# A change to a kernel

A Trainium2 kernel in raw Bass. Each change is traced through the code before it is run; then its result is given, and at the end why.

## The inputs

From the reference program:

~~~python
kernel_name = 'mk_adaln_d2_jaxref_r8_429ca6'
~~~

The reference program's inputs, by name, type and shape:

~~~text
L0_attn_x: float32 [32, 256, 128]
L0_attn_w_q: float32 [128, 128]
L0_attn_w_k: float32 [128, 128]
L0_attn_w_v: float32 [128, 128]
L0_attn_g_q: float32 [8]
L0_attn_g_k: float32 [8]
L0_attn_w_o: float32 [128, 128]
L0_attn_b_o: float32 [128]
L0_attn_gamma: float32 [128]
L0_attn_beta: float32 [128]
L0_ffn_controller: float32 [128, 32, 4]
L0_ffn_f1: float32 [128, 32, 4, 32]
L0_ffn_bias: float32 [32, 4, 32]
L0_ffn_f2: float32 [32, 4, 32, 128]
L0_c: float32 [32, 128]
L0_wmod: float32 [128, 768]
L1_attn_Wq: float32 [128, 128]
L1_attn_bq: float32 [128]
L1_attn_Wk: float32 [128, 128]
L1_attn_bk: float32 [128]
L1_attn_Wv: float32 [128, 128]
L1_attn_bv: float32 [128]
L1_attn_Wo: float32 [128, 128]
L1_attn_bo: float32 [128]
L1_ffn_w1_w: float32 [512, 128]
L1_ffn_w1_s: float32 [512]
L1_ffn_w2_w: float32 [512, 128]
L1_ffn_w2_s: float32 [512]
L1_ffn_h1_w: float32 [512, 512]
L1_ffn_h1_s: float32 [512]
L1_ffn_h2_w: float32 [512, 512]
L1_ffn_h2_s: float32 [512]
L1_ffn_w3_w: float32 [128, 512]
L1_ffn_w3_s: float32 [128]
L1_c: float32 [32, 128]
L1_wmod: float32 [128, 768]
~~~

## The kernel

This version passes the check below. Parts that the changes do not touch are left out, as marked.

~~~python
from contextlib import ExitStack
import numpy as np
import concourse.bass as bass
from concourse import mybir
F32 = mybir.dt.float32
F32R = mybir.dt.float32r
F16 = mybir.dt.float16
BF16 = mybir.dt.bfloat16
I32 = mybir.dt.int32
ALU = mybir.AluOpType
ACT = mybir.ActivationFunctionType
AX = mybir.AxisListType
P = 128
B = 32
T = 256
D = 128
TT = T // P
H = 16
HD = D // H
G = 4
MOD = 6 * D
LN_EPS = 1e-5
CHUNKS = 8
UNIT = 257
UNIT_PAD = 260
# ... lines 26 to 29 left out
SPLIT_SCALE = 64.0
COLLAPSE, SHARPNESS = 0.27, 15.0
# ... lines 32 to 40 left out
def wait(eng, sem, n):
    if isinstance(n, int) and n <= 0:
        return
    eng.wait_ge(sem, n)
# ... lines 45 to 55 left out
def score_bound(nc, ctx, dram, sbuf, psum):
    def sem(name):
        return dram["semaphores"].enter_context(nc.semaphore("s1_" + name))
    def sb(name, shape, dt=F32):
        return ctx.enter_context(nc.sbuf_tensor("s1_" + name, shape, dt))
    modcol, ident, wqk, bqk, small = (sbuf[k] for k in ("modcol", "ident", "wqk1", "bqk1", "small_scores"))
# ... lines 62 to 100 left out
def setup_phase(nc, ctx, dram, sbuf, psum, attention):
    def sem(name):
        return dram["semaphores"].enter_context(nc.semaphore(name))
# ... lines 104 to 125 left out
    with nc.Block() as block:
# ... lines 127 to 180 left out
        def _(dve):
# ... lines 182 to 189 left out
            def part(layer, which):
                return mod_ps[:, layer, which * D:(which + 1) * D]
            gates = ((0, GA), (0, GB), (1, GA))
# ... lines 193 to 228 left out
def attention_0(nc, ctx, dram, sbuf, psum, following):
# ... lines 230 to 234 left out
    def sb(name, shape, dt=F32):
        return ctx.enter_context(nc.sbuf_tensor("a0_" + name, shape, dt))
# ... lines 237 to 244 stand in the diff
    by_gate, wg = sb("by_gate", [P, 2, D]), sb("wg", [P, 2, H])
    stats1, stats2 = sb("stats1", [P, TT, 6]), sb("stats2", [P, TT, 6])
# ... lines 247 to 250 left out
    hT, xnT = [sb(f"hT{i}", [P, T]) for i in range(2)], sb("xnT", [P, T])
# ... lines 252 to 259 stand in the diff
    gT, oT = sb("gT", [P, T]), sb("oT", [P, T])
    unread, ones16 = sb("unread", [P, 1]), sb("ones16", [P, 2], F16)
    SC = [psum[:, 1024 * i:1024 * (i + 1)] for i in range(2)]
    PO = psum[:, 2048:2048 + UNIT]
# ... lines 264 to 270 stand in the diff
    scaled_done, h_done = sem("scaled"), sem("h")
# ... lines 272 to 278 stand in the diff
    scores_ready, probs_ready, heads_done = map(sem, ("scores_ready", "probs_ready", "heads_done"))
    gT_done, oT_done, wo_done, projected, x_biased, x_done = map(
        sem, ("gT", "oT", "wo_gated", "projected", "x_biased", "x_done"))
# ... lines 282 to 294 left out
    def there(b):
        return not isinstance(b, int) or 0 <= b < B
# ... lines 297 to 303 stand in the diff
        wait(sp, mod_norm_loaded, n * 16)
# ... lines 305 to 309 left out
    def rstd(pool, n, moments, vareps, out, moments_done, vareps_done, out_done, used):
        wait(pool, out_done, n)
        pool.wait_ge(moments_done, n + 1)
        nc.gpsimd.tensor_tensor(vareps[:, :], moments[:, :, 1], eps[:, 0:TT], ALU.add).then_inc(vareps_done, 1)
        pool.wait_ge(vareps_done, n + 1)
        wait(pool, used, n)
        nc.gpsimd.tensor_tensor(out[:, :], vareps[:, :], minus_half[:, 0:TT], ALU.pow).then_inc(out_done, 1)
    def modulate(pool, n, p):
# ... lines 318 to 320 left out
        nc.gpsimd.tensor_tensor(scaled[:, :, :], xhat[:, :, :],
                                mod_norm[p][:, 0:1, :].broadcast_to([P, TT, D]), ALU.mult).then_inc(scaled_done, 1)
        pool.wait_ge(scaled_done, n + 1)
        wait(pool, turned, n)
        nc.gpsimd.tensor_tensor(h[:, :, :], scaled[:, :, :],
                                mod_norm[p][:, 1:2, :].broadcast_to([P, TT, D]), ALU.add).then_inc(h_done, 1)
    def norm_1(pool, n):
        rstd(pool, n, moments1, vareps1, rstd1, moments1_done, vareps1_done, rstd1_done, xhat_done)
    def norm_2(pool, n):
        rstd(pool, n, moments2, vareps2, rstd2, moments2_done, vareps2_done, rstd2_done, xn_done)
# ... lines 331 to 346 left out
    def stats_1(dve, n):
# ... lines 348 to 354 left out
    def norm_1a(dve, n):
        moments_of(dve, n, stats1, moments1, stats1_done, moments1_done, xhat_done)
    def norm_1b(dve, n):
        wait(dve, scaled_done, n)
        standardise(dve, n, lambda t: tile(n, t)[:, 0, :], xhat, moments1, rstd1, rstd1_done, xhat_done)
# ... lines 360 to 366 left out
    def norm_2b(dve, n):
        wait(dve, turned, n)
        standardise(dve, n, lambda t: h[:, t, :], xn, moments2, rstd2, rstd2_done, xn_done)
    bound_squares, bound_sums, bound_reduces, sbuf["bound"] = score_bound(nc, ctx, dram, sbuf, psum)
    def part(p, i):
        return stack[p][:, :, :, i, :].rearrange("p k h d -> p (k h) d")
    def normed():
        return qkn[:, :, :, :].rearrange("p k t (h d) -> p (k t h) d", d=HD)
    def run():
        with nc.Block() as block:
# ... lines 377 to 399 left out
            def _(pe):
# ... lines 401 to 407 stand in the diff
                    last.then_inc(turned, 1)
                def project_qk(n):
                    pe.wait_ge(xnT_done, n + 1)
                    wait(pe, qkn_done, n)
                    for t in range(TT):
# ... lines 413 to 420 stand in the diff
                                                    wg[:, :, :].rearrange("p k h -> p (k h)"), start=True, stop=True)
                    if there(b + 1):
                        for t in range(TT):
                            last = nc.tensor.matmul(PV[:, t * D:(t + 1) * D], hT[1 - p][:, t * P:(t + 1) * P], wv[:, :], start=True, stop=True)
# ... lines 425 to 432 stand in the diff
                                                       stack[p][:, 1, t * H + G * g:t * H + G * (g + 1), :, :].rearrange("p h s d -> p (h s d)"),
# ... lines 434 to 453 stand in the diff
                    if c == 0:
                        pe.wait_ge(kT_done, b + 1)
                        pe.wait_ge(qT_done, b + 1)
                    wait(pe, probs_ready, b * CHUNKS + (c - 1))
                    for kb in range(TT):
                        for r in range(2):
                            rows = slice(32 * (r0 + r), 32 * (r0 + r) + 32)
                            last = nc.tensor.matmul(SC[c % 2][:, (TT * r + kb) * T:(TT * r + kb + 1) * T],
                                                    kT[p][rows, g, kb * P:(kb + 1) * P], qT[p][rows, g, :], start=True, stop=True)
                    last.then_inc(scores_ready, 1)
                def heads(b, p, g):
                    if g == 0:
                        wait(pe, oT_done, b)
                        pe.wait_ge(values_done, b + 1)
                    pe.wait_ge(probs_ready, b * CHUNKS + (2 * g + 2))
# ... lines 469 to 481 stand in the diff
                    last.then_inc(projected, 1)
# ... lines 483 to 517 stand in the diff
                def square(n):
                    act.wait_ge(qk_psum, n + 1)
# ... lines 520 to 558 stand in the diff
                def gate_out(n, p):
                    pool.wait_ge(mod_gate_loaded[p], n * 8 + (16 - 8 * p))
                    wait(pool, projected, n - 1)
                    nc.gpsimd.tensor_tensor(wo_gated[p][:, :], wo[:, :], mod_gate[p][:, 0, :], ALU.mult).then_inc(wo_done, 1)
                    pool.wait_ge(xhat_done, n + 1)
                    nc.gpsimd.tensor_tensor(tiles(n), tiles(n), mod_gate[p][:, 1:2, :].broadcast_to([P, TT, D]),
                                            ALU.add).then_inc(x_biased, 1)
                def pair_up(dst, src):
                    return nc.gpsimd.tensor_tensor(dst, src, ones16[:, 0:1].unsqueeze(2).unsqueeze(3).broadcast_to([P, TT * H, 2, HD]), ALU.mult)
                def double_queries(n, p):
# ... lines 569 to 583 stand in the diff
                nc.gpsimd.memset(ones16[:, :], 1.0).then_inc(ones_set, 1)
                pool.wait_ge(ones_set, 1)
# ... lines 586 to 595 stand in the diff
                    wait(dve, newton, n * RSQRT_STEPS)
                    nc.vector.tensor_reduce(norm2[:, :], squares[:, :, :], AX.X, ALU.add).then_inc(norm2_done, 1)
                def newton_step(n, k):
                    if k == 1:
                        dve.wait_ge(norm2_done, n + 1)
                        ins = nc.vector.tensor_scalar(norm2c[:, :], norm2[:, :], NORM_FLOOR, (RSQRT_LEAD * SPLIT_SCALE) ** -2, ALU.max, ALU.mult)
# ... lines 602 to 621 left out
                    if k == 9:
                        wait(dve, gate_in_done, n)
# ... lines 624 to 626 left out
                def scale(n):
                    dve.wait_ge(newton, n * RSQRT_STEPS + RSQRT_STEPS)
                    wait(dve, lo_done, n)
                    nc.vector.tensor_tensor(qkn[:, :, :, :].rearrange("p k t (h d) -> p t k h d", d=HD),
# ... lines 631 to 641 stand in the diff
                def double_keys(n, p):
                    dve.wait_ge(lo_done, n + 1)
                    nc.vector.tensor_copy(stack[p][:, 1, :, 2:4, :], stack[p][:, 1, :, 0:2, :]).then_inc(key_stacked, 1)
                def logits_out(n):
                    dve.wait_ge(vl_psum, n + 1)
                    wait(dve, gate_in_done, n)
                    nc.vector.tensor_copy(logits[:, :], PL).then_inc(logits_done, 1)
# ... lines 649 to 655 stand in the diff
                                            rnorm[:, :].rearrange("p (a g r) -> p a r g", a=2 * TT, r=G), ALU.mult).then_inc(gate_in_done, 1)
                def values(n, p):
                    dve.wait_ge(vl_psum, n + 2)
                    dve.wait_ge(gates_done, n + 1)
                    wait(dve, heads_done, n * G - G)
                    nc.vector.tensor_tensor(vdiag[p], PV.rearrange("p (a r d) -> p a r d", r=G, d=HD),
                                            gate_k[:, :].rearrange("p (a r) -> p a r", r=G).unsqueeze(3).broadcast_to([P, TT * G, G, HD]),
                                            ALU.mult).then_inc(values_done, 1)
                def keys_out(n, p):
                    dve.wait_ge(kstack_psum, n + 1)
                    wait(dve, scores_ready, n * CHUNKS - CHUNKS)
                    nc.vector.tensor_copy(kT[p][:, :, :].rearrange("p g k -> p (g k)"), PT16).then_inc(kT_done, 1)
# ... lines 668 to 674 stand in the diff
                    wait(dve, projected, n)
                    nc.vector.scalar_tensor_tensor(out=oT[:, :], in0=PO[:, 0:T], scalar=PO[:, T:UNIT], in1=gT[:, :],
                                                   op0=ALU.add, op1=ALU.mult).then_inc(oT_done, 1)
# ... lines 678 to 713 stand in the diff
                    if ahead:
                        stats_2(dve, b + 3, 1)
# ... lines 716 to 736 stand in the diff
                        bound_squares(dve)
# ... lines 738 to 751 left out
    return run, {"load": load, "norm_1": norm_1, "modulate": modulate, "norm_2": norm_2, "stats_1": stats_1, "norm_1a": norm_1a,
                 "norm_1b": norm_1b, "stats_2": stats_2, "norm_2a": norm_2a, "norm_2b": norm_2b}
# ... lines 754 to 756 left out
CB_ = 8
# ... lines 758 to 763 left out
def experts_opening(nc, ctx, dram, sbuf):
    def sem(name):
        return dram["semaphores"].enter_context(nc.semaphore("e_" + name))
    def sb(name, shape, dt=F32):
        return ctx.enter_context(nc.sbuf_tensor("e_" + name, shape, dt))
    X, minus_half, eps = (sbuf[k] for k in ("X", "minus_half", "eps"))
# ... lines 770 to 783 left out
    def root(pool, n):
        wait(pool, moments_done, n + 1)
        nc.gpsimd.tensor_tensor(vareps[:, :], moments[:, :, 1], eps[:, 0:TT], ALU.add).then_inc(vareps_done, 1)
# ... lines 787 to 817 left out
def experts_0(nc, ctx, dram, sbuf, psum, opening, following):
    def sem(name):
        return dram["semaphores"].enter_context(nc.semaphore("e_" + name))
    def sb(name, shape, dt=F32):
        return ctx.enter_context(nc.sbuf_tensor("e_" + name, shape, dt))
    X, ident, minus_half, eps = (sbuf[k] for k in ("X", "ident", "minus_half", "eps"))
    ctrl, f1, f2, bias, tie, first_row, piece0 = sbuf["experts"]
    gates = sb("gates", [P, CB_, D])
# ... lines 826 to 844 left out
    bank = [psum[:, 512 * i:512 * (i + 1)] for i in range(8)]
# ... lines 846 to 851 left out
    turned, turned_done, logits_psum, best_done, takenT_done = map(
        sem, ("turned", "turned_done", "logits_psum", "best", "takenT"))
    sent_done, inner_psum, inner_done, relued_done = map(sem, ("sent", "inner_psum", "inner", "relued"))
    given_psum, given_dve, given_act = map(sem, ("given_psum", "given_dve", "given_act"))
    turned_back, givenT_dve, givenT_act, out_psum, delta_done, x_done = map(
# ... lines 857 to 877 left out
    with nc.Block() as block:
# ... lines 879 to 898 left out
        def _(pe):
            def turn(i):
# ... lines 901 to 1056 left out
        def turned_out(eng, copy, done, m, q):
            wait(eng, turned_back, m * TB_ + (q + 1))
            wait(eng, out_psum, m * CB_ + (q // TT - 1))
            copy(givenT[q % 4][:, :, :].rearrange("p g d -> p (g d)"), B_TURN[q % 2]).then_inc(done, 1)
        @block.scalar
        def _(act):
            def front_out(i):
# ... lines 1064 to 1066 left out
                part = slice(0 if front(i) else T, 2 * T if front(i - 1) else T)
# ... lines 1068 to 1118 left out
        def _(pool):
            def residual(n):
                wait(pool, delta_done, n + 1)
                nc.gpsimd.tensor_tensor(tiles(n), tiles(n), delta[n % 2][:, :, :], ALU.add).then_inc(x_done, 1)
# ... lines 1123 to 1237 left out
    def sb(name, shape, dt=F32):
        if name not in sbuf["a1"]:
            sbuf["a1"][name] = ctx.enter_context(nc.sbuf_tensor("a1_" + name, shape, dt))
        return sbuf["a1"][name]
    X, ident, minus_half, eps, modcol = (sbuf[k] for k in ("X", "ident", "minus_half", "eps", "modcol"))
# ... lines 1243 to 1246 left out
    xhat, hT = sb("xhat", [P, TT, D]), [sb(f"hT{i}", [P, T]) for i in range(2)]
# ... lines 1248 to 1251 left out
    qT = [sb(f"qT{i}", [P, G, T], F32R) for i in range(2)]
    kT = [sb(f"kT{i}", [P, G, T], F32R) for i in range(2)]
    probs = sb("probs", [P, 4, 2, TT, T])
# ... lines 1255 to 1258 left out
    PT, PQ = psum[:, 2560:3072], psum[:, 3072:3584]
# ... lines 1260 to 1263 left out
    turned, hT_done, qk_psum, qk_done, v_psum, values_done = map(sem, ("turned", "hT", "qk_psum", "qk", "v_psum", "values"))
    by_cos_done, rope_products, rope_done, hi_done, stacks_done = map(sem, ("by_cos", "rope_products", "rope", "hi", "stacks"))
    stacks_psum, even_out, odd_out = map(sem, ("stacks_psum", "even_out", "odd_out"))
    scores_ready, probs_ready, heads_done = map(sem, ("scores_ready", "probs_ready", "heads_done"))
    sums_done, sums_turned, recip_done, heads_tok_done = map(sem, ("sums", "sums_turned", "recip", "heads_tok"))
    heads_turned, oT_done, projected, delta_done, x_biased, x_done = map(
        sem, ("heads_turned", "oT", "projected", "delta", "x_biased", "x_done"))
# ... lines 1271 to 1308 left out
        def turn(n):
            pe.wait_ge(xhat_done, n + 1)
            wait(pe, values_done, n - 1)
            for t in range(TT):
                last = nc.tensor.transpose(PT[:, t * P:(t + 1) * P], xhat[:, t, :], ident[:, :])
            last.then_inc(turned, 1)
        def project_qk(n, p):
            pe.wait_ge(hT_done, n + 1)
            wait(pe, odd_out, n * 2)
            for t in range(TT):
                last = nc.tensor.matmul(PQ[:, t * 2 * D:(t + 1) * 2 * D], hT[p][:, t * P:(t + 1) * P], wqk[:, :], start=True, stop=True)
            last.then_inc(qk_psum, 1)
# ... lines 1321 to 1401 left out
        def project_out(n):
            pe.wait_ge(oT_done, n + 1)
            for t in range(TT):
                last = nc.tensor.matmul(PP[:, T + t * D:T + (t + 1) * D], oT[:, t * P:(t + 1) * P], wo[:, :], start=True, stop=True)
            last.then_inc(projected, 1)
# ... lines 1407 to 1534 left out
        def turned_out(n, p):
            dve.wait_ge(turned, n + 1)
            wait(dve, qk_psum, n - 1)
            wait(dve, v_psum, n - 1)
            nc.vector.tensor_scalar(hT[p][:, :], PT[:, 0:T], mod(0, n), mod(1, n), ALU.mult, ALU.add).then_inc(hT_done, 1)
# ... lines 1540 to 1689 left out
    def sb(name, shape, dt=F32):
        sbuf["a1"][name] = ctx.enter_context(nc.sbuf_tensor("a1_" + name, shape, dt))
        return sbuf["a1"][name]
    X, ident, ident16, minus_half, eps, modcol = (sbuf[k] for k in ("X", "ident", "ident16", "minus_half", "eps", "modcol"))
    wqk, bqk, rope = (sbuf[k] for k in ("wqk1", "bqk1", "rope"))
    stats, moments, vareps, rstd = sb("stats", [P, TT, 6]), sb("moments", [P, TT, 2]), sb("vareps", [P, TT]), sb("rstd", [P, TT])
    xhat, hT = sb("xhat", [P, TT, D]), [sb("hT0", [P, T])]
# ... lines 1697 to 1701 left out
    PT, PQ = psum[:, 2560:3072], psum[:, 3072:3584]
    stats_done, moments_done, vareps_done, rstd_done, xhat_done = map(sem, ("stats", "moments", "vareps", "rstd", "xhat"))
    turned, hT_done, qk_psum, qk_done, v_psum, values_done = map(sem, ("turned", "hT", "qk_psum", "qk", "v_psum", "values"))
    by_cos_done, rope_products, rope_done, hi_done, stacks_done = map(sem, ("by_cos", "rope_products", "rope", "hi", "stacks"))
    kstack_psum, qstack_psum, kT_done, qT_done = map(sem, ("kstack_psum", "qstack_psum", "kT", "qT"))
# ... lines 1707 to 1712 left out
    def turn(pe, n):
        pe.wait_ge(xhat_done, n + 1)
        wait(pe, values_done, n - 1)
        wait(pe, qT_done, n - 1)
        for t in range(TT):
            last = nc.tensor.transpose(PT[:, t * P:(t + 1) * P], xhat[:, t, :], ident[:, :])
        last.then_inc(turned, 1)
    def project_qk(pe, n, p):
        pe.wait_ge(hT_done, n + 1)
        wait(pe, kT_done, n - 1)
        for t in range(TT):
            last = nc.tensor.matmul(PQ[:, t * 2 * D:(t + 1) * 2 * D], hT[p][:, t * P:(t + 1) * P], wqk[:, :], start=True, stop=True)
        last.then_inc(qk_psum, 1)
# ... lines 1726 to 1755 left out
    def turned_out(dve, n, p):
        dve.wait_ge(turned, n + 1)
        wait(dve, qk_psum, n - 1)
        wait(dve, v_psum, n - 1)
        nc.vector.tensor_scalar(hT[p][:, :], PT[:, 0:T], mod(0, n), mod(1, n), ALU.mult, ALU.add).then_inc(hT_done, 1)
# ... lines 1761 to 1792 left out
def attention_1_bounded(nc, ctx, dram, sbuf, psum, ffn_opening, opening):
# ... lines 1794 to 1800 left out
    def sb(name, shape, dt=F32):
        if name not in sbuf["a1"]:
            sbuf["a1"][name] = ctx.enter_context(nc.sbuf_tensor("a1_" + name, shape, dt))
        return sbuf["a1"][name]
    X, ident, ident16 = (sbuf[k] for k in ("X", "ident", "ident16"))
# ... lines 1806 to 1808 left out
    hT, qstack, kstack = opening["hT"], opening["qstack"], opening["kstack"]
# ... lines 1810 to 1812 left out
    qT = [sb(f"qT16_{i}", [P, G, T], F16) for i in range(2)]
    kT = [sb(f"kT16_{i}", [P, G, T], F16) for i in range(2)]
    probs = sb("probs", [P, 4, 2, TT, T])
# ... lines 1816 to 1818 left out
    PT, PQ = psum[:, 2560:3072], psum[:, 3072:3584]
    PV = PT[:, T:2 * T]
    PP = psum[:, 3584:4096]
    PT16, PQ16 = PT.bitcast(F16), PQ.bitcast(F16)
    mod_gate_loaded = [sem(f"mod_gate_loaded{i}") for i in range(2)]
    xhat_done, hT_done, qk_done, v_psum, values_done, stacks_done = map(sem, ("xhat", "hT", "qk", "v_psum", "values", "stacks"))
    zeroed, ones_done = map(sem, ("zeroed", "ones"))
    kstack_psum, qstack_psum, kT_done, qT_done = map(sem, ("kstack_psum", "qstack_psum", "kT", "qT"))
    scores_ready, probs_ready, heads_done = map(sem, ("scores_ready", "probs_ready", "heads_done"))
    sums_done, sums_turned, recip_done, heads_tok_done = map(sem, ("sums", "sums_turned", "recip", "heads_tok"))
    heads_turned, oT_done, wo_done, projected, x_biased, x_done = map(
        sem, ("heads_turned", "oT", "wo_gated", "projected", "x_biased", "x_done"))
# ... lines 1831 to 1839 left out
    def there(b):
        return not isinstance(b, int) or 0 <= b < B
# ... lines 1842 to 1871 left out
        def turn_queries(n, p):
            pe.wait_ge(values_done, n + 1)
            for t in range(TT):
                for g in range(G):
                    src = qstack[p][:, t * H + G * g:t * H + G * (g + 1), :, :].rearrange("p h s d -> p (h s d)")
                    last = nc.tensor.transpose(PT16[:, g * T + t * P:g * T + (t + 1) * P], src, ident16[:, :])
            last.then_inc(qstack_psum, 1)
# ... lines 1879 to 1915 left out
        def project_out(n, p):
            pe.wait_ge(oT_done, n + 1)
            pe.wait_ge(wo_done, n + 1)
            for t in range(TT):
                last = nc.tensor.matmul(PP[:, T + t * D:T + (t + 1) * D], oT[:, t * P:(t + 1) * P], wo_gated[p][:, :], start=True, stop=True)
            last.then_inc(projected, 1)
# ... lines 1922 to 1960 left out
    def scalar(act):
# ... lines 1962 to 1970 left out
        def prob(b, c):
            act.wait_ge(scores_ready, b * CHUNKS + (c + 1))
            wait(act, heads_done, b * G + (c // 2 - 1))
            nc.scalar.activation(probs[:, c % 4, :, :, :].rearrange("p r k q -> p (r k q)"), SC[c % 2], ACT.Exp,
                                 scale=float(np.float32(1.0) / np.sqrt(np.float32(HD))) / SPLIT_SCALE ** 2).then_inc(probs_ready, 1)
# ... lines 1976 to 2016 left out
    def vector(dve):
        def values(n, p):
# ... lines 2019 to 2031 left out
        def queries_out(n, p):
            dve.wait_ge(qstack_psum, n + 1)
            wait(dve, scores_ready, n * CHUNKS - CHUNKS)
            nc.vector.tensor_copy(qT[p][:, :, :].rearrange("p g k -> p (g k)"), PT16).then_inc(qT_done, 1)
# ... lines 2036 to 2048 left out
        def residual(n):
            dve.wait_ge(projected, n + 1)
            dve.wait_ge(x_biased, n + 1)
            nc.vector.tensor_tensor(tiles(n), tiles(n), PP[:, T:2 * T].rearrange("p (t d) -> p t d", t=TT), ALU.add).then_inc(x_done, 1)
# ... lines 2053 to 2117 left out
def ffn_1_opening(nc, ctx, dram, sbuf, psum):
# ... lines 2119 to 2121 left out
    def sb(name, shape, dt=F32):
        sbuf["ffn"][name] = ctx.enter_context(nc.sbuf_tensor("ffn_" + name, shape, dt))
        return sbuf["ffn"][name]
    X, ident, minus_half, eps, modcol = (sbuf[k] for k in ("X", "ident", "minus_half", "eps", "modcol"))
# ... lines 2126 to 2129 left out
    stats_done, moments_done, vareps_done, rstd_done, xhat_done, turned = map(
        sem, ("stats", "moments", "vareps", "rstd", "xhat", "turned"))
    full_done, hi_done, lo_done, psum_done = map(sem, ("full0", "hi0", "lo0", "psum0"))
# ... lines 2133 to 2167 left out
    def turn(pe, n):
        pe.wait_ge(xhat_done, n + 1)
        wait(pe, full_done, n)
        for t in range(FTT):
            last = nc.tensor.transpose(turned_psum[:, t * P:(t + 1) * P], xhat[:, t, :], ident[:, :])
        last.then_inc(turned, 1)
# ... lines 2174 to 2204 left out
def ffn_1(nc, ctx, dram, sbuf, psum, split, opening):
# ... lines 2206 to 2210 left out
    def sb(name, shape, dt=F32):
        if name not in sbuf["ffn"]:
            sbuf["ffn"][name] = ctx.enter_context(nc.sbuf_tensor("ffn_" + name, shape, dt))
        return sbuf["ffn"][name]
    X, ident = sbuf["X"], sbuf["ident"]
# ... lines 2216 to 2222 left out
    bank = [psum[:, 512 * i:512 * (i + 1)] for i in range(8)]
    full_done = [sem(f"full{i}") for i in range(4)]
    hi_done, lo_done = [sem(f"hi{i}") for i in range(4)], [sem(f"lo{i}") for i in range(4)]
# ... lines 2226 to 2228 left out
    y_done, turned_back, x_done = sem("y"), sem("turned_back"), sem("x_done")
# ... lines 2230 to 2247 left out
    def pair(m):
# ... lines 2249 to 2264 left out
    def tensor(pe):
# ... lines 2266 to 2277 left out
        def turn(n):
            wait(pe, x_done, n - 3)
            opening["turn"](pe, n)
        def gates(n, m):
# ... lines 2282 to 2332 left out
    def scalar(act):
# ... lines 2334 to 2341 left out
        def gelu(layer, n, m):
            act.wait_ge(psum_done[layer], n * KH + (m + 1))
            wait(act, psum_done[layer + 1], n * sums[layer + 1])
            nc.scalar.activation(full[layer + 1][:, m, :], bank[m % 2], ACT.Gelu,
                                 scale=scales[:, 1 + layer, m:m + 1]).then_inc(full_done[layer + 1], 1)
            if split:
                nc.scalar.activation(hi[layer + 1][:, m, :], bank[m % 2], ACT.Gelu,
                                     scale=scales[:, 1 + layer, m:m + 1]).then_inc(hi_done[layer + 1], 1)
# ... lines 2350 to 2396 left out
    def vector(dve):
# ... lines 2398 to 2416 left out
        def residual(n):
            dve.wait_ge(turned_back, n + 1)
            nc.vector.tensor_tensor(tiles(n), tiles(n), bank[6].rearrange("p (t d) -> p t d", t=FTT), ALU.add).then_inc(x_done, 1)
        def step(n):
# ... lines 2421 to 2438 left out
            if not first:
                residual(n - 1)
# ... lines 2441 to 2446 left out
        residual(NT - 1)
    return {"sync": sync, "tensor": tensor, "scalar": scalar, "gpsimd": gpsimd, "vector": vector}
def adaln_program(nc, ins, out):
    with ExitStack() as ctx:
        def sb(name, shape, dt=F32):
            return ctx.enter_context(nc.sbuf_tensor(name, shape, dt))
        psum_all = ctx.enter_context(nc.psum_tensor("psum_all", [P, 8 * 512], F32))
        psum = psum_all[:, :]
        X = sb("X", [P, B * TT, D])
# ... lines 2456 to 2462 stand in the diff
                        for lo in range(0, n, CHECK)]
# ... lines 2464 to 2466 left out
        dram = {
            "x": x_view, "table": table,
            "condT": [ins["c0T"], ins["c1T"]], "wmod": [ins["wmod0"], ins["wmod1"]],
            "bo": [ins["bo0"], ins["bo1"]], "check_pieces": check_pieces,
        }
        dram["semaphores"] = ctx
        dram["table_stored"] = ctx.enter_context(nc.semaphore("table_stored"))
        dram["first_x_loaded"] = [ctx.enter_context(nc.semaphore(f"first_x_loaded{n}")) for n in range(FIRST)]
# ... lines 2475 to 2481 stand in the diff
        dram["loads"] += [
# ... lines 2483 to 2494 left out
        with ExitStack() as layer:
            def sbe(name, shape, dt=F32):
                return layer.enter_context(nc.sbuf_tensor(name, shape, dt))
# ... lines 2498 to 2507 left out
            with ExitStack() as part:
# ... lines 2509 to 2515 stand in the diff
                    (sbuf["wqk0"][:, :], ins["wqk0"]), (sbuf["wv0"][:, :], ins["wv0"]), (sbuf["wo0"][:, :], ins["wo0"]),
# ... lines 2517 to 2520 left out
                dram["fills"] += [(v[:, :, :, :], 0.0) for v in sbuf["vpad"]]
                dram["fills"] += [(sbuf["probs"][:, :, :, :, T:UNIT_PAD].rearrange("p c r k q -> p (c r k) q"), 1.0)]
                run_attention, opening = attention_0(nc, part, dram, sbuf, psum, followed)
# ... lines 2524 to 2528 left out
        with ExitStack() as layer:
            def sb2(name, shape, dt=F32):
                return layer.enter_context(nc.sbuf_tensor(name, shape, dt))
# ... lines 2532 to 2539 left out
            with ExitStack() as part:
                def sb1(name, shape, dt=F32):
                    return part.enter_context(nc.sbuf_tensor(name, shape, dt))
# ... lines 2543 to 2629 left out
~~~

## The check

Each version is built for the chip and then run in the instruction-level simulator with its race detector on. The run must end, and the outputs must be finite and agree with the reference within bounds. A version can fail by a data race, a semaphore race, a deadlock, NaN or inf, wrong values, a read of memory that it has not written, or a refusal by the build. The simulator fills memory that was never written with NaN and refuses most reads of bytes that still belong to an earlier tile. The race detector takes semaphore waits and drains, with what follows from them, as order. Queue order serves between TensorE's matmuls and transposes, except in the row-tile case below; on another engine it does not order a compute instruction's write after an earlier compute instruction's read, whatever the distance. It also counts as data races, when nothing orders them, two engines on one PSUM bank and 32-partition quadrant, reads included; two matmuls from different row tiles of one tiling mode into one bank and quadrant; and two Pool instructions in which different Q7 cores both read or both write the same 16 partitions, the cores being counted from each operand's start partition. A wait on an engine's compute instruction covers its earlier compute instructions. Most reads of SBUF or PSUM bytes last written under another tensor's name are refused, padding included.

## Change 1, to the kernel above

~~~diff
--- before.py
+++ after.py
@@ -237,8 +237,8 @@
     X, ident, ident16 = sbuf["X"], sbuf["ident"], sbuf["ident16"]
     vpad, probs = sbuf["vpad"], sbuf["probs"]
     wqk, wv, wo, gammacol, betacol, gqk = (sbuf[k] for k in ("wqk0", "wv0", "wo0", "gamma", "beta", "gqk"))
-    minus_half, eps, biases = sbuf["minus_half"], sbuf["eps"], sbuf["biases"]
-    tanh_bias, gate_k_bias, gate_q_bias = (biases[:, i:i + 1] for i in range(3))
+    minus_half, eps = sbuf["minus_half"], sbuf["eps"]
+    tanh_bias, gate_k_bias, gate_q_bias = -COLLAPSE * SHARPNESS, 0.625, 0.3125
     mod_norm = [sb(f"mod_norm{i}", [P, 2, D]) for i in range(2)]
     mod_gate = [sb(f"mod_gate{i}", [P, 2, D]) for i in range(2)]
     wo_gated = [sb(f"wo_gated{i}", [P, D]) for i in range(2)]
@@ -252,8 +252,9 @@
     squares, qkn = sb("squares", [P, 64, HD]), sb("qkn", [P, 2, TT, D])
     norm2, norm2c, seed, rnorm = (sb(n, [P, 64]) for n in ("norm2", "norm2c", "seed", "rnorm"))
     nw = [sb(f"newton{i}", [P, 64]) for i in range(6)]
-    logits, gate_in, gate_tanh = sb("logits", [P, 64]), sb("gate_in", [P, 64]), sb("gate_tanh", [P, 2, TT, H])
-    gate_k, gate_q = sb("gate_k", [P, TT * H]), [sb(f"gate_q{i}", [P, TT, D]) for i in range(2)]
+    logits, gate_in, gate_k = sb("logits", [P, 64]), sb("gate_in", [P, 64]), sb("gate_k", [P, TT * H])
+    tanh_k = sb("tanh_k", [P, TT * H])
+    tanh_q = [sb(f"tanh_q{i}", [P, TT, D]) for i in range(2)]
     stack = [sb(f"stack{i}", [P, 2, TT * H, 4, HD], F16) for i in range(2)]
     qT = [sb(f"qT{i}", [P, G, T], F16) for i in range(2)]
     kT = [sb(f"kT{i}", [P, G, T], F16) for i in range(2)]
@@ -264,7 +265,7 @@
     PT, PQ = psum[:, 2560:3072], psum[:, 3072:3584]
     PV, PL = PT[:, 0:T], PT[:, T:T + 64]
     PG, PP = psum[:, 3584:3840], psum[:, 3840:4096]
-    PT16 = PT.bitcast(F16)
+    PT16, PG16 = PT.bitcast(F16), psum[:, 3584:4096].bitcast(F16)
     ones_set, x_loaded, mod_norm_loaded, wg_done = map(sem, ("ones_set", "x_loaded", "mod_norm_loaded", "wg"))
     mod_gate_loaded = [sem(f"mod_gate_loaded{i}") for i in range(2)]
     stats1_done, moments1_done, vareps1_done, rstd1_done, xhat_done = map(sem, ("stats1", "moments1", "vareps1", "rstd1", "xhat"))
@@ -272,7 +273,7 @@
     stats2_done, moments2_done, vareps2_done, rstd2_done, xn_done = map(sem, ("stats2", "moments2", "vareps2", "rstd2", "xn"))
     turned, hT_done, xnT_done, qk_psum, vl_psum = map(sem, ("turned", "hT", "xnT", "qk_psum", "vl_psum"))
     squares_done, norm2_done, newton, qkn_done, logits_done = map(sem, ("squares", "norm2", "newton", "qkn", "logits"))
-    gate_in_done, gate_tanh_done, gates_done, values_done = map(sem, ("gate_in", "gate_tanh", "gates", "values"))
+    gate_in_done, tanh_k_done, gates_done, values_done = map(sem, ("gate_in", "tanh_k", "gates", "values"))
     hi_done, lo_done, key_stacked, query_stacked, qT_done, kT_done = map(
         sem, ("hi", "lo", "key_stacked", "query_stacked", "qT", "kT"))
     kstack_psum, qstack_psum, gates_psum = map(sem, ("kstack_psum", "qstack_psum", "gates_psum"))
@@ -297,7 +298,7 @@
     def up_to(n):
         return min(n, B) if isinstance(n, int) else n
     def every(eng, step):
-        for b in range(-3, B + 2):
+        for b in range(-3, B + 1):
             step(b, b % 2)
     def load(sp, n, p):
         wait(sp, h_done, n - 1)
@@ -401,7 +402,8 @@
                 def turn(n):
                     pe.wait_ge(h_done, n + 1)
                     pe.wait_ge(xn_done, n + 1)
-                    wait(pe, qT_done, n - 1)
+                    wait(pe, values_done, n - 1)
+                    wait(pe, logits_done, n)
                     for i, src in enumerate((h, xn)):
                         for t in range(TT):
                             last = nc.tensor.transpose(PT[:, (i * TT + t) * P:(i * TT + t + 1) * P], src[:, t, :], ident[:, :])
@@ -413,8 +415,8 @@
                         last = nc.tensor.matmul(PQ[:, t * 2 * D:(t + 1) * 2 * D], xnT[:, t * P:(t + 1) * P], wqk[:, :], start=True, stop=True)
                     last.then_inc(qk_psum, 1)
                 def project_logits_v(b, p):
-                    pe.wait_ge(hT_done, up_to(b + 3))
                     pe.wait_ge(xnT_done, up_to(b + 3))
+                    wait(pe, kT_done, up_to(b + 2))
                     if there(b + 2):
                         for t in range(TT):
                             last = nc.tensor.matmul(PL[:, t * 2 * H:(t + 1) * 2 * H], xnT[:, t * P:(t + 1) * P],
@@ -425,8 +427,7 @@
                     last.then_inc(vl_psum, 1)
                 def turn_keys(n, p):
                     pe.wait_ge(key_stacked, n + 1)
-                    pe.wait_ge(values_done, n + 1)
-                    pe.wait_ge(logits_done, up_to(n + 2))
+                    pe.wait_ge(xnT_done, up_to(n + 2))
                     for t in range(TT):
                         for g in range(G):
                             last = nc.tensor.transpose(PT16[:, g * T + t * P:g * T + (t + 1) * P],
@@ -434,20 +435,20 @@
                                                        ident16[:, :])
                     last.then_inc(kstack_psum, 1)
                 def turn_queries(n, p):
-                    pe.wait_ge(kT_done, n + 1)
                     pe.wait_ge(query_stacked, n + 1)
+                    wait(pe, x_done, n - 2)
+                    wait(pe, gT_done, n - 1)
                     for t in range(TT):
                         for g in range(G):
-                            last = nc.tensor.transpose(PT16[:, g * T + t * P:g * T + (t + 1) * P],
+                            last = nc.tensor.transpose(PG16[:, g * T + t * P:g * T + (t + 1) * P],
                                                        stack[p][:, 0, t * H + G * g:t * H + G * (g + 1), :, :].rearrange("p h s d -> p (h s d)"),
                                                        ident16[:, :])
                     last.then_inc(qstack_psum, 1)
                 def turn_gates(n, p):
                     pe.wait_ge(gates_done, n + 1)
-                    wait(pe, gT_done, n)
-                    wait(pe, x_done, n - 1)
+                    pe.wait_ge(qT_done, up_to(n + 2))
                     for t in range(TT):
-                        last = nc.tensor.transpose(PG[:, t * P:(t + 1) * P], gate_q[p][:, t, :], ident[:, :])
+                        last = nc.tensor.transpose(PG[:, t * P:(t + 1) * P], tanh_q[p][:, t, :], ident[:, :])
                     last.then_inc(gates_psum, 1)
                 def scores(b, p, c):
                     g, r0 = c // 2, c % 2 * 2
@@ -469,13 +470,12 @@
                     for kb in range(TT):
                         for r in range(G):
                             last = nc.tensor.matmul(PO[32 * r:32 * r + 32, :], vpad[p][:, kb, G * r + g, :],
-                                                    probs[:, (2 * g + r // 2) % 4, r % 2, kb, 0:UNIT],
+                                                    probs[:, 2 * g + r // 2, r % 2, kb, 0:UNIT],
                                                     start=(g == 0 and kb == 0), stop=(g == G - 1 and kb == TT - 1))
                     last.then_inc(heads_done, 1)
                 def project_out(n, p):
                     pe.wait_ge(oT_done, n + 1)
                     pe.wait_ge(wo_done, n + 1)
-                    pe.wait_ge(gT_done, up_to(n + 2))
                     wait(pe, x_done, n)
                     for t in range(TT):
                         last = nc.tensor.matmul(PP[:, t * D:(t + 1) * D], oT[:, t * P:(t + 1) * P], wo_gated[p][:, :], start=True, stop=True)
@@ -483,35 +483,40 @@
                 def step(b, p):
                     if isinstance(b, int) and b == -2:
                         pe.wait_ge(wg_done, 2)
-                    for pair in range(CHUNKS // 2):
-                        if there(b):
-                            scores(b, p, 2 * pair)
-                            scores(b, p, 2 * pair + 1)
-                        if pair == 0:
-                            if isinstance(b, int) and b == 0:
-                                turn(2)
-                            if there(b - 1):
-                                heads(b - 1, 1 - p, G - 1)
-                            if isinstance(b, int) and b == B:
-                                bound_sums(pe)
-                            if there(b + 2):
-                                project_qk(b + 2)
-                            if there(b + 2) or there(b + 1):
-                                project_logits_v(b, p)
-                        elif there(b):
-                            heads(b, p, pair - 1)
-                        if pair == 1 and there(b + 1):
-                            turn_keys(b + 1, 1 - p)
-                        if pair == 2:
-                            if there(b + 1):
-                                turn_queries(b + 1, 1 - p)
-                            if there(b):
-                                turn_gates(b, p)
-                        if pair == 3:
-                            if there(b - 1):
-                                project_out(b - 1, 1 - p)
-                            if there(b + 3) and not (isinstance(b, int) and b == -1):
-                                turn(b + 3)
+                    if there(b):
+                        scores(b, p, 0)
+                        scores(b, p, 1)
+                    if b == 0:
+                        turn(2)
+                    if there(b + 2):
+                        project_qk(b + 2)
+                    if there(b + 1):
+                        turn_keys(b + 1, 1 - p)
+                        turn_queries(b + 1, 1 - p)
+                    if there(b):
+                        scores(b, p, 2)
+                        scores(b, p, 3)
+                    if there(b - 1):
+                        heads(b - 1, 1 - p, 2)
+                        heads(b - 1, 1 - p, 3)
+                    if b == B:
+                        bound_sums(pe)
+                    if there(b):
+                        scores(b, p, 4)
+                        scores(b, p, 5)
+                    if there(b + 2) or there(b + 1):
+                        project_logits_v(b, p)
+                    if there(b):
+                        turn_gates(b, p)
+                    if there(b - 1):
+                        project_out(b - 1, 1 - p)
+                    if there(b + 3) and b != -1:
+                        turn(b + 3)
+                    if there(b):
+                        scores(b, p, 6)
+                        scores(b, p, 7)
+                        heads(b, p, 0)
+                        heads(b, p, 1)
                 every(pe, step)
             @block.scalar
             def _(act):
@@ -520,39 +525,51 @@
                     wait(act, norm2_done, n)
                     nc.scalar.activation(squares[:, :, :].rearrange("p a d -> p (a d)"), PQ, ACT.Square).then_inc(squares_done, 1)
                 def gate(n, p):
+                    by_kind = gate_in[:, :].rearrange("p (t k v) -> p t k v", t=TT, k=2)
                     act.wait_ge(gate_in_done, n + 1)
-                    wait(act, gates_done, n)
-                    nc.scalar.activation(gate_tanh[:, :, :, :].rearrange("p k t v -> p t k v"),
-                                         gate_in[:, :].rearrange("p (t k v) -> p t k v", t=TT, k=2),
-                                         ACT.Tanh, scale=0.5 / SPLIT_SCALE).then_inc(gate_tanh_done, 1)
+                    nc.scalar.activation(tanh_k[:, :].rearrange("p (t v) -> p t v", t=TT), by_kind[:, :, 1, :],
+                                         ACT.Tanh, scale=0.5 / SPLIT_SCALE).then_inc(tanh_k_done, 1)
                     wait(act, gates_psum, n - 1)
+                    nc.scalar.activation(tanh_q[p][:, :, :].rearrange("p t (v d) -> p t v d", d=HD),
+                                         by_kind[:, :, 0, :].unsqueeze(3).broadcast_to([P, TT, H, HD]), ACT.Tanh, scale=0.5 / SPLIT_SCALE)
+                    act.wait_ge(tanh_k_done, n + 1)
                     wait(act, values_done, n)
-                    act.wait_ge(gate_tanh_done, n + 1)
-                    nc.scalar.activation(gate_k[:, :], gate_tanh[:, 1, :, :].rearrange("p t v -> p (t v)"), ACT.Identity,
-                                         bias=gate_k_bias, scale=0.375)
-                    nc.scalar.activation(gate_q[p][:, :, :].rearrange("p t (v d) -> p (t v) d", d=HD),
-                                         gate_tanh[:, 0, :, :].rearrange("p t v -> p (t v)").unsqueeze(2).broadcast_to([P, TT * H, HD]),
-                                         ACT.Identity, bias=gate_q_bias, scale=0.1875).then_inc(gates_done, 1)
+                    nc.scalar.activation(gate_k[:, :], tanh_k[:, :], ACT.Identity, bias=gate_k_bias, scale=0.375).then_inc(gates_done, 1)
                 def gT_out(n):
                     act.wait_ge(gates_psum, n + 1)
+                    wait(act, projected, n)
                     wait(act, oT_done, n)
-                    nc.scalar.copy(gT[:, :], PG).then_inc(gT_done, 1)
+                    nc.scalar.activation(gT[:, :], PG, ACT.Identity, bias=gate_q_bias, scale=0.1875).then_inc(gT_done, 1)
+                def hT_out(n, p):
+                    act.wait_ge(turned, n + 1)
+                    wait(act, vl_psum, n)
+                    nc.scalar.copy(hT[p][:, :], PT[:, 0:T]).then_inc(hT_done, 1)
+                def split_high(n, p):
+                    act.wait_ge(qkn_done, n + 1)
+                    wait(act, kstack_psum, n - 1)
+                    wait(act, qstack_psum, n - 1)
+                    nc.scalar.copy(part(p, 0), normed()).then_inc(hi_done, 1)
                 def prob(b, c):
                     act.wait_ge(scores_ready, b * CHUNKS + (c + 1))
-                    wait(act, heads_done, b * G + (c // 2 - 1))
-                    nc.scalar.activation(probs[:, c % 4, :, :, 0:T].rearrange("p r k q -> p (r k) q"),
+                    wait(act, heads_done, b * G - G + (c // 2 + 1))
+                    nc.scalar.activation(probs[:, c, :, :, 0:T].rearrange("p r k q -> p (r k) q"),
                                          SC[c % 2].rearrange("p (a q) -> p a q", q=T), ACT.Tanh,
                                          bias=tanh_bias, scale=SHARPNESS / SPLIT_SCALE ** 2).then_inc(probs_ready, 1)
                 def step(b, p):
                     for c in range(CHUNKS):
                         if there(b):
                             prob(b, c)
-                        if c == 0 and there(b + 1):
+                        if c == 0 and there(b + 2):
+                            square(b + 2)
+                        if c == 1 and there(b + 1):
                             gate(b + 1, 1 - p)
-                        if c == 1 and there(b + 2):
-                            square(b + 2)
-                        if c == 5 and there(b):
-                            gT_out(b)
+                        if c == 5:
+                            if there(b):
+                                gT_out(b)
+                            if there(b + 3):
+                                hT_out(b + 3, 1 - p)
+                            if there(b + 2):
+                                split_high(b + 2, p)
                 every(act, step)
             @block.gpsimd
             def _(pool):
@@ -569,15 +586,14 @@
                     pool.wait_ge(lo_done, n + 1)
                     pair_up(stack[p][:, 0, :, 3:1:-1, :], stack[p][:, 0, :, 0:2, :]).then_inc(query_stacked, 1)
                 def step(b, p):
-                    fresh = there(b + 3) and not (isinstance(b, int) and b == -3)
-                    if fresh:
-                        norm_1(pool, b + 3)
+                    if there(b + 3) and b != -3:
                         modulate(pool, b + 3, 1 - p)
+                        norm_2(pool, b + 3)
                     if there(b):
                         gate_out(b, p)
-                    if fresh:
-                        norm_2(pool, b + 3)
-                    if isinstance(b, int) and b in (B - 2, B - 1):
+                    if there(b + 4):
+                        norm_1(pool, b + 4)
+                    if b in (B - 2, B - 1):
                         following["root"](pool, b - (B - 2))
                     if there(b + 2):
                         double_queries(b + 2, p)
@@ -586,10 +602,9 @@
                 every(pool, step)
             @block.vector
             def _(dve):
-                def turned_out(n, p):
-                    dve.wait_ge(turned, n + 1)
+                def xnT_out(n):
+                    dve.wait_ge(hT_done, n + 1)
                     wait(dve, vl_psum, n)
-                    nc.vector.tensor_copy(hT[p][:, :], PT[:, 0:T]).then_inc(hT_done, 1)
                     nc.vector.tensor_scalar(xnT[:, :], PT[:, T:2 * T], gammacol[:, :], betacol[:, :], ALU.mult, ALU.add).then_inc(xnT_done, 1)
                 def square_sums(n):
                     dve.wait_ge(squares_done, n + 1)
@@ -631,11 +646,6 @@
                                             PQ.rearrange("p (t k h d) -> p t k h d", t=TT, k=2, d=HD),
                                             rnorm[:, :].rearrange("p (t k h) -> p t k h", t=TT, k=2).unsqueeze(4).broadcast_to([P, TT, 2, H, HD]),
                                             ALU.mult).then_inc(qkn_done, 1)
-                def split_high(n, p):
-                    dve.wait_ge(qkn_done, n + 1)
-                    wait(dve, kstack_psum, n - 1)
-                    wait(dve, qstack_psum, n - 1)
-                    nc.vector.tensor_copy(part(p, 0), normed()).then_inc(hi_done, 1)
                 def split_low(n, p):
                     dve.wait_ge(hi_done, n + 1)
                     nc.vector.tensor_tensor(part(p, 1), normed(), part(p, 0), ALU.subtract).then_inc(lo_done, 1)
@@ -649,7 +659,7 @@
                 def gate_sums(n):
                     dve.wait_ge(newton, n * RSQRT_STEPS + RSQRT_STEPS)
                     dve.wait_ge(logits_done, n + 1)
-                    wait(dve, gate_tanh_done, n)
+                    wait(dve, gates_done, n)
                     def by_value(ap):
                         return ap.rearrange("p (a r g) -> p a r g", a=2 * TT, r=G)
                     nc.vector.tensor_tensor(by_value(gate_in[:, :]), by_value(logits[:, :]),
@@ -668,7 +678,7 @@
                 def queries_out(n, p):
                     dve.wait_ge(qstack_psum, n + 1)
                     wait(dve, scores_ready, n * CHUNKS - CHUNKS)
-                    nc.vector.tensor_copy(qT[p][:, :, :].rearrange("p g k -> p (g k)"), PT16).then_inc(qT_done, 1)
+                    nc.vector.tensor_copy(qT[p][:, :, :].rearrange("p g k -> p (g k)"), PG16).then_inc(qT_done, 1)
                 def heads_out(n):
                     dve.wait_ge(heads_done, n * G + G)
                     dve.wait_ge(gT_done, n + 1)
@@ -678,36 +688,22 @@
                 def residual(n):
                     dve.wait_ge(projected, n + 1)
                     dve.wait_ge(x_biased, n + 1)
+                    dve.wait_ge(gT_done, up_to(n + 2))
                     nc.vector.tensor_tensor(tiles(n), tiles(n), PP.rearrange("p (t d) -> p t d", t=TT), ALU.add).then_inc(x_done, 1)
                 def step(b, p):
-                    older, old, new, next_, turns = there(b - 2), there(b - 1), there(b + 1), there(b + 2), there(b + 3)
-                    ahead = turns and not (isinstance(b, int) and b == -3)
+                    old, new, next_ = there(b - 1), there(b + 1), there(b + 2)
+                    turns, fresh = there(b + 3), there(b + 4)
+                    ahead = turns and b != -3
                     def newton_of(*ks):
                         if next_:
                             for k in ks:
                                 newton_step(b + 2, k)
-                    if ahead:
-                        stats_1(dve, b + 3)
-                    if older:
-                        residual(b - 2)
-                    if ahead:
-                        norm_1a(dve, b + 3)
-                    if old:
-                        heads_out(b - 1)
-                    if isinstance(b, int) and b == B:
-                        bound_reduces(dve)
-                    if new:
-                        values(b + 1, 1 - p)
-                    if next_:
-                        logits_out(b + 2)
-                    if ahead:
-                        norm_1b(dve, b + 3)
                     if next_:
                         square_sums(b + 2)
-                    newton_of(1)
                     if new:
                         keys_out(b + 1, 1 - p)
-                    newton_of(2)
+                        queries_out(b + 1, 1 - p)
+                    newton_of(1, 2)
                     if ahead:
                         stats_2(dve, b + 3, 0)
                     newton_of(3)
@@ -716,21 +712,33 @@
                     newton_of(4)
                     if ahead:
                         norm_2a(dve, b + 3)
+                    if old:
+                        heads_out(b - 1)
+                    if b == B:
+                        bound_reduces(dve)
                     newton_of(5, 6)
-                    if new:
-                        queries_out(b + 1, 1 - p)
-                    newton_of(7, 8, 9)
                     if ahead:
                         norm_2b(dve, b + 3)
+                    if new:
+                        values(b + 1, 1 - p)
+                    if next_:
+                        logits_out(b + 2)
+                    newton_of(7, 8, 9)
                     if next_:
                         scale(b + 2)
+                    if old:
+                        residual(b - 1)
+                    if fresh:
+                        stats_1(dve, b + 4)
+                        norm_1a(dve, b + 4)
+                    if turns:
+                        xnT_out(b + 3)
+                    if next_:
                         gate_sums(b + 2)
-                    if turns:
-                        turned_out(b + 3, 1 - p)
-                    if next_:
-                        split_high(b + 2, p)
                         split_low(b + 2, p)
                         double_keys(b + 2, p)
+                    if fresh:
+                        norm_1b(dve, b + 4)
                     if isinstance(b, int) and b == B - 1:
                         following["modulate"](dve, 0)
                         following["centre"](dve, 1)
@@ -2456,7 +2464,7 @@
         sbuf = {
             "X": X, "ident": sb("ident", [P, P]), "ident16": sb("ident16", [P, P], F16),
             "modcol": sb("modcol", [P, 5, B]), "minus_half": sb("minus_half", [P, 8]),
-            "eps": sb("eps", [P, 8]), "biases": sb("biases", [P, 3]),
+            "eps": sb("eps", [P, 8]),
             "small_scores": sb("small_scores", [1, 1], I32), "exact_weights": sb("exact_weights", [1, 1], I32),
         }
         check_pieces = [ins[k][:, lo:lo + CHECK] for k, n in (("w1", HID), ("w2", HID), ("h1", KH * HID), ("h2", KH * HID), ("w3", KH * D))
@@ -2475,7 +2483,6 @@
         dram["out"], dram["out_stored"] = out_view, ctx.enter_context(nc.semaphore("out_stored"))
         dram["loads"] = [(sbuf["ident"][:, :], ins["ident"])]
         dram["fills"] = [(sbuf["minus_half"][:, :], -0.5), (sbuf["eps"][:, :], LN_EPS)]
-        dram["fills"] += [(sbuf["biases"][:, i:i + 1], v) for i, v in enumerate((-COLLAPSE * SHARPNESS, 0.625, 0.3125))]
         dram["experts_loaded"], dram["ffn_loaded"] = ctx.enter_context(nc.semaphore("experts_loaded")), ctx.enter_context(nc.semaphore("ffn_loaded"))
         sbuf["wqk1"], sbuf["wv1"], sbuf["wo1"] = sb("wqk1", [P, 2 * D]), sb("wv1", [P, D]), sb("wo1", [P, D])
         sbuf["bqk1"], sbuf["bv1"], sbuf["rope"] = sb("bqk1", [P, 2 * D]), sb("bv1", [P, TT * D]), sb("rope", [P, 2, TT, HD])
@@ -2509,7 +2516,7 @@
                 def sb0(name, shape, dt=F32):
                     return part.enter_context(nc.sbuf_tensor(name, shape, dt))
                 sbuf["vpad"] = [sb0(f"vpad{i}", [P, TT, H, 32]) for i in range(2)]
-                sbuf["probs"] = sb0("probs", [P, 4, 2, TT, UNIT_PAD])
+                sbuf["probs"] = sb0("probs", [P, CHUNKS, 2, TT, UNIT_PAD])
                 sbuf["wqk0"], sbuf["wv0"], sbuf["wo0"] = sb0("wqk0", [P, 2 * D]), sb0("wv0", [P, D]), sb0("wo0", [P, D])
                 sbuf["gamma"], sbuf["beta"], sbuf["gqk"] = sb0("gammacol", [P, 1]), sb0("betacol", [P, 1]), sb0("gqk", [P, 2, D])
                 dram["loads"] += [
~~~

### Trace

1. Hunks in order.
- Biases become Python floats. `gate_tanh`/`gate_q` become `tanh_k`/`tanh_q`. `PG16` is all of bank 7 (3584:4096), which also holds `PG` and `PP`.
- `gate_tanh_done` becomes `tanh_k_done`. `every` now ends at b = B (32).
- `turn`, `project_logits_v`, `turn_keys`, `turn_queries`, `turn_gates` and `project_out` get new waits. Queries are transposed into bank 7 instead of bank 5.
- `heads` indexes eight probability chunks. The PE step is reordered.
- ACT: `gate` is rewritten, `gT_out` applies the affine, and `hT_out` and `split_high` arrive from DVE.
- Pool and DVE steps are reordered; `residual` gains a `gT_done` wait.
- The `biases` buffer and its fills go; `probs` doubles.

2. Space and operands. `probs` goes from 16640 to 8·2·2·260·4 = 33280 bytes per partition. The full total cannot be formed because other allocations are left out. The Trainium skill describes ACTIVATE with immediate scale and bias, so the float biases are legal for the engine. The affine moved past the transpose gives the same 0.1875·tanh + 0.3125.

3. Start-up: does turn(2) lock anything? It sits in PE step 0, after `scores(0, ·, 0)` and `scores(0, ·, 1)`, which need only kT_done 1 and qT_done 1 from DVE step -1. It then needs values_done 1 and logits_done 2, also from DVE step -1 and ahead of `xnT_out(2)`. ACT step -1 stands at `hT_out(2)` until turned 3, and nothing PE needs before turn(2) lies behind that. `project_qk(2)` then gets xnT_done 3, and `turn_keys(1)` gets key_stacked 2 after `split_high(1)`. No cycle.

4. Middle trip b = 5, PE against ACT. `square(7)` after prob(5,0) needs `project_qk(7)`, which precedes `scores(5, ·, 2)`. prob(5,4) waits heads_done 20-4+3 = 19, given by `heads(4, ·, 2)`, before scores 4 and 5. `gT_out(5)` waits projected 5, from `project_out(4)`, which needs oT_done 5 from `heads_out(4)`, fed by `heads(4, ·, 3)`. All of these are upstream, so the steady state runs.

5. Probability buffers. `wait(act, heads_done, b * G - G + (c // 2 + 1))` covers exactly the previous item's group c//2, whose `heads` reads `2 * g + r // 2`. Closed.

6. ACT `gate`: can Tanh n overwrite `tanh_k` while Identity n-1 still reads it? Queue order would not serve on ACT. `gate_sums(n)` has `wait(dve, gates_done, n)`, and Tanh n waits gate_in_done n+1, so Identity n-1 is finished. `tanh_q` carries no increment, but gates_done on a later ACT instruction covers it. Its reuse is held by gates_psum n-1.

7. Bank 5. `turn(n)` waits values_done n-1 and logits_done n. `xnT_out` waits hT_done, so ACT and DVE do not read together. `turn_keys(n)` waits `xnT_done` up_to(n + 2). `project_logits_v` waits kT_done up_to(b + 2). In step B-2 `turn_keys(B-1)` waits key_stacked B, an increment that follows the last `values` and `logits_out` of DVE step B-3. Ordered throughout.

8. `split_high` on ACT. The `stack` reuse is held by kstack_psum and qstack_psum n-1. `split_low` waits hi_done, and `scale` waits lo_done n, which implies hi_done n. The move keeps its order.

9. Bank 7, steady state at step b. `turn_queries(b+1)` waits x_done b-1 (that is `residual(b-2)`) and gT_done b. `queries_out` follows; `turn_gates(b)` waits qT_done b+2; `project_out(b-1)` follows; `gT_out(b)` waits projected b; `residual(b-1)` waits gT_done b+1. Next step `turn_queries(b+2)` waits x_done b. So the previous residual's read of `PP` is fenced off only by `wait(pe, x_done, n - 2)` inside `turn_queries`.

10. The last trips: what fences bank 7 when `turn_queries` stops? It runs under `if there(b + 1):`. At b = B-1 = 31, there(32) is false, so it is skipped. DVE step 30 issued `residual(29)`, reading `PP` in bank 7 on all partitions and raising x_done to 30. PE step 31 reaches `turn_gates(31)`, whose waits are `pe.wait_ge(gates_done, n + 1)` = 32 and `pe.wait_ge(qT_done, up_to(n + 2))` = 32. The removed line `wait(pe, x_done, n - 1)` asked for x_done 30, exactly that residual.

11. Does anything else carry `residual(29)` to PE before `turn_gates(31)`?
- qT_done 32 comes from `queries_out(31)`, early in DVE step 30, before `residual(29)`.
- gates_done 32 comes from `gate(31)` in ACT step 30; it depends on gate_in_done 32, from DVE step 29.
- The scores and heads of step 31 wait probs_ready. Those probabilities wait only scores_ready and heads_done; the preceding `gT_out(30)` waits oT_done 30, from `heads_out(29)`, which is earlier than `residual(29)` in DVE step 30.
- `heads(30, ·, 0)` at the end of PE step 30 waits oT_done 30 too, and values_done 31 from DVE step 29.
- `project_out(29)` in step 30 waits x_done 29, one residual short.
- `project_logits_v` is skipped at b = 31, and so are `project_qk` and `turn`.
- `project_out(30)` waits x_done 30, but it is issued after `turn_gates(31)`.

No chain exists. `gT_out(30)`, by contrast, is covered through probs_ready, so only the DVE read is exposed.

12. Consequence. PE writes `PG` (columns 3584:3840) while DVE may read `PP` (3840:4096): same bank 7, same quadrants, different columns. The Trainium skill's PSUM page says two engines on one bank and quadrant collide even on disjoint columns, and the check counts that as a data race.

13. Remaining tail. At b = B, `project_out(31)` waits x_done 31, and `residual(31)` waits gT_done up_to(33) = 32, which exists. The run ends without deadlock.

14. Weighing. The middle is sound; the unseen space total and bias handling are lesser risks. The missing order in step 31 holds on every schedule as an absent edge. The forecast is a PSUM bank conflict between `turn_gates(31)` and `residual(29)`.

Verdict before the run: it fails with a data race (chance of passing: 10 in 100).

### Result

The version failed with a data race.

~~~text
PsumBankConflict: PSUM bank conflict (core 0): PE WRITE(psum_all) and the earlier DVE READ(psum_all) both use PSUM bank 7, partitions 0-31, and nothing orders them: the earlier instruction is DVE instruction #1147 and engine PE is only synchronized with DVE instructions through #1145.
Prior Instruction I-9397 : DVE TensorTensor wait:S[a0_gT]>=31 out=[dt.float32@X_set+7424:[[8192, 128], [1, 256]]] in=[dt.float32@X_set+7424:[[8192, 128], [1, 256]], dt.float32@psum_all_set+3840:[[4096, 128], [1, 256]]] op=AluOpType.add  update:S[a0_x_done]++1
Current Instruction I-4479 :  PE Matmult wait:S[a0_qT]>=32 out=[dt.float32@psum_all_set+3584:[[4096, 128], [1, 128]]] in=[dt.float32@ident_set:[[128, 128], [1, 128]], dt.float32@a0_tanh_q1_set:[[256, 128], [1, 128]]] start_tensor_calc=True stop_tensor_calc=True is_transpose=True tile_size=(128, 128) tile_position=(0, 0) 
~~~

## Trying a fix

Steps 10 and 11 found this. DVE #1147 is `residual(29)` (`a0_gT` at least 31, reading `PP`); PE's transpose with `a0_qT` at least 32 is `turn_gates(31)`. It needs `x_done` 30 itself, because the last trip has no `turn_queries`.

~~~diff
--- before.py
+++ after.py
@@ -447,4 +447,5 @@
                 def turn_gates(n, p):
                     pe.wait_ge(gates_done, n + 1)
+                    wait(pe, x_done, n - 1)
                     pe.wait_ge(qT_done, up_to(n + 2))
                     for t in range(TT):
~~~

`turn_gates(31)` now waits for `x_done` 30, which `residual(29)` raises. That residual needs `projected` 30 and `gT_done` 31, both from step 30, so no cycle arises. On earlier trips `turn_queries` already asks for the same count. `project_out(31)` stays ordered by `oT_done` 32 and `x_done` 31. The remaining risk is the unseen hand-over after step 31, including `bound_sums` and the experts' opening, which the first fault may have hidden. Chance of passing: 82 in 100.

The patched version passed the check.

The run confirms that the added wait closes the race and that the tail behind it, whose risk the forecast left open, passes; the patched version was not run on a chip. It is a cure: the step-31 transpose now follows the residual that read the bank. Earlier trips already had this order, so it gives up only an overlap that was the fault. Moving `project_out` ahead of `turn_gates` might also serve, untested.

## Why change 1 failed

The deciding rule is the check's, and the PSUM page's of the Trainium skill: two engines on one bank and quadrant need an order, disjoint columns included. Before the change `wait(pe, x_done, n - 1)` in `turn_gates` protected these lines on every trip. On a chip nothing orders the pair either, and the PSUM page gives PSUM_COLLISION, status 1004 and mostly wrong read data if they overlap; not run.

The trace in hindsight. The forecast was right. Steps 10 to 12 decided it: the skipped `turn_queries`, the two remaining waits of `turn_gates(31)`, and the search for any other chain. Step 9 is false: it says that only the `x_done` wait inside `turn_queries` fences off the previous residual in the steady state. Before it, `project_qk(b + 2)` waits xnT_done b+3 and `turn_keys(b + 1)` waits key_stacked b+2, and DVE work after `residual(b - 2)` in its step b-1 raises both, so they fence that read too. These blocks are skipped at b = 31 as well, so the forecast does not depend on it. Step 1 is false where it lists `project_out` among the blocks that get new waits: the diff only takes `pe.wait_ge(gT_done, up_to(n + 2))` out of it. Step 2 left the space total open because allocations are left out; the version was built and ran, which settles it. The patched version differs only by the restored wait, so the doubts on `tanh_k`, bank 5, `stack` and the tail raise no failure in that run.

To carry over. When a wait is dropped because a neighbouring block now carries it, check the trips on which that block is skipped by its own condition, here the last item, and list which waits remain before another engine uses the PSUM bank again.
